# A change to a kernel

A Trainium2 kernel in raw Bass. Each change is traced through the code before it is run; then its result is given, and at the end why.

## The inputs

From the reference program:

~~~python
kernel_name = 'mk_metaformer_d1_conv_nhwc256_r2_977fab'
~~~

The reference program's inputs, by name, type and shape:

~~~text
x: float32 [4, 32, 32, 128]
L0_conv_w_offset: float32 [3, 3, 128, 27]
L0_conv_b_offset: float32 [27]
L0_conv_filt: float32 [128, 128, 3, 3]
L0_ffn_gate_w: float32 [128, 8]
L0_ffn_gate_b: float32 [8]
L0_ffn_W1: float32 [8, 128, 256]
L0_ffn_b1: float32 [8, 256]
L0_ffn_W2: float32 [8, 256, 128]
L0_ffn_b2: float32 [8, 128]
~~~

## The kernel

This version passes the check below. Parts that the changes do not touch are left out, as marked.

~~~python
from contextlib import ExitStack
import concourse.bass as bass
from concourse import mybir
F32 = mybir.dt.float32
BF16 = mybir.dt.bfloat16
I32 = mybir.dt.int32
U32 = mybir.dt.uint32
ALU = mybir.AluOpType
ACT = mybir.ActivationFunctionType
AX_X = mybir.AxisListType.X
P = 128
IMAGES, SIDE = 4, 32
C = 128
TAPS = 9
OFFS = 3 * TAPS
TILE = 4
TILES = SIDE // TILE
BANDS = IMAGES * SIDE // TILE
BPI = BANDS // IMAGES
REACH = 2
HALO = REACH + 1
WIN = TILE + 2 * HALO
Q = WIN * WIN
PADDED = SIDE + 2 * HALO
BORDER_ROWS = PADDED - 1
HATS = 2 * WIN
PARTS = 3
SLOT = PARTS * HATS
# ... lines 29 to 32 left out
EXPERTS, HID = 8, 256
HALVES = HID // P
BLOCK = 256
SUBS = BLOCK // P
REGION = P * BANDS + BLOCK
BLOCKS = (2 * P * BANDS + EXPERTS * (BLOCK - 1)) // BLOCK
ROW = C + 1
W_UP = HID + HALVES
# ... lines 41 to 46 stand in the diff
T_BLKROW = T_BLK + BLOCKS
T_COLS = T_BLKROW + BLOCKS
# ... lines 49 to 52 left out
def window_constants():
# ... lines 54 to 60 left out
    rel = np.zeros((P, TAPS, 2, WIN), np.float32)
    rel[:, :, 0, :] = (dy[:, None] + ky[None, :] + HALO)[:, :, None] - j
    rel[:, :, 1, :] = (dx[:, None] + kx[None, :] + HALO)[:, :, None] - j
    spread = np.zeros((2, PARTS, 2, WIN, 2, 2, Q), np.float32)
    q = np.arange(Q)
    for odd in range(2):
        for part in range(PARTS):
            spread[odd, part, 0, q // WIN, odd, 0, q] = 1
            spread[odd, part, 1, q % WIN, odd, 1, q] = 1
    spread = spread.reshape(2 * SLOT, 4 * Q)
# ... lines 71 to 78 left out
    table = np.concatenate([
        e, e * REGION, np.arange(P * BANDS // BLOCK) * BLOCK, np.tril(np.ones((EXPERTS, EXPERTS))).ravel(),
        np.arange(BLOCKS), np.arange(BLOCKS) * BLOCK]).astype(np.float32)
    token = np.arange(BANDS)[None, :, None] * P + p[:, None, None]
    dest = (token + np.arange(2) * (P * BANDS)).astype(np.int32)
    padding = np.zeros((P, SUBS, ROW), np.int32)
    padding[:, :, C] = 2 * P * BANDS + np.arange(SUBS) * P + p[:, None]
    return {
        "rel": rel.reshape(P, TAPS * HATS),
        "spread": spread,
# ... lines 89 to 91 left out
        "before": np.triu(np.ones((P, P), np.float32), 1),
        "table": np.broadcast_to(table, (P, T_COLS)).copy(),
        "dest": dest,
        "padding": padding,
    }
def program(nc, x_rows, x_tiles, w_offset, b_offset, filt, gate_w, gate_b, experts,
            rel, spread, fold, base, ident, before, table, dest, padding, out):
    with ExitStack() as ctx:
        def sb(name, shape, dt=F32):
            return ctx.enter_context(nc.sbuf_tensor(name, shape, dt))
        def sem(name):
            return ctx.enter_context(nc.semaphore(name))
        xpad = nc.dram_tensor("xpad", [IMAGES, PADDED, PADDED, C], F32, kind="Internal").ap()
        routed = nc.dram_tensor("routed", [EXPERTS * REGION + BLOCK, ROW], F32, kind="Internal").ap()
        result = nc.dram_tensor("result", [2 * P * BANDS + BLOCK, C], F32, kind="Internal").ap()
        rel_sb = sb("rel_sb", [P, TAPS * HATS])
        spread_f = sb("spread_f", [2 * SLOT, 4, Q])
        spread_sb = sb("spread_sb", [2 * SLOT, 4, Q], BF16)
        fold_sb = sb("fold_sb", [P, OFFS])
        ident_sb = sb("ident_sb", [P, P])
        identb_sb = sb("identb_sb", [P, P], BF16)
        before_f = sb("before_f", [P, P])
        before_sb = sb("before_sb", [P, P], BF16)
        every_sb = sb("every_sb", [P, P], BF16)
        table_sb = sb("table_sb", [P, T_COLS])
        dest_sb = sb("dest_sb", [P, BANDS, 2], I32)
        padding_sb = sb("padding_sb", [P, SUBS, ROW], I32)
        woff_sb = sb("woff_sb", [C, TAPS, 32])
        boff_sb = sb("boff_sb", [P, OFFS])
        filt_sb = sb("filt_sb", [C, TAPS, C])
        gw_sb = sb("gw_sb", [C, EXPERTS])
        gb_sb = sb("gb_sb", [P, EXPERTS])
        w_all = sb("w_all", [P, EXPERTS, WROW])
# ... lines 125 to 130 stand in the diff
        x1 = sb("x1", [P, BANDS, C])
        xnT = sb("xnT", [C, 2, SIDE + 2, SIDE + 2])
# ... lines 133 to 141 left out
        near_n = sb("near_n", [P, IMAGES])
# ... lines 143 to 150 left out
        S = sb("S", [Q, 2, TAPS * P])
        xwin = sb("xwin", [Q, 2, TILES, C])
# ... lines 153 to 171 left out
        corner = wide[:, :].rearrange("p (q k c) -> p q k c", q=4, k=TAPS)
# ... lines 173 to 182 left out
        slot = sb("slot", [P, 2, 2], U32)
        payload = sb("payload", [P, 2, 2, ROW])
        e_all = sb("e_all", [P, BANDS, EXPERTS])
        e_sum = sb("e_sum", [P, BANDS])
        share = sb("share", [P, 2, BANDS])
        count = sb("count", [1, EXPERTS])
        over_t = sb("over_t", [1, EXPERTS, P * BANDS // BLOCK])
# ... lines 190 to 194 left out
        blk_e = sb("blk_e", [1, BLOCKS])
        blk_first = sb("blk_first", [1, BLOCKS])
        blk_row = sb("blk_row", [1, BLOCKS])
        blk_i = sb("blk_i", [1, BLOCKS, 2], I32)
        pad_row = sb("pad_row", [1, EXPERTS], I32)
        w_blk = sb("w_blk", [P, RING, W_UP])
        rows_in = sb("rows_in", [P, RING, SUBS, ROW])
        to_a = sb("to_a", [P, RING, SUBS], I32)
        to_b = sb("to_b", [P, RING, SUBS], I32)
# ... lines 204 to 211 stand in the diff
        for name in (
            "settled tables_ready zeroed border_written x_in_0 x_in_1 x_in_2 x_in_3 x1_loaded experts_loaded early_loaded consts_loaded "
            "stats8 std8 rstd8 xn_ready xn_stored_first xn_stored_rest xnT_psum xnT_ready conv_psum conv_ready fold_psum "
            "offs_ready mask_ready near_ready near_psum far_ready dve_stat8 dve_hat dve_stat dve_rstd dve_slow "
            "pool_step dist_ready hat_ready hi_ready hat3_ready hatT_psum hatT_ready y_psum x_psum y_ready S_ready "
# ... lines 217 to 225 stand in the diff
        block = ctx.enter_context(nc.Block())
        def image_view(bank_ap):
# ... lines 228 to 231 left out
        def settle(eng):
            eng.sem_inc(s.settled, 1)
# ... lines 234 to 237 left out
        def block_loop(eng, step):
            for place in range(RING):
                step(0, place)
            with eng.Fori(1, TURNS - 1) as turn:
# ... lines 242 to 249 left out
        def is_last(turn, place):
            return isinstance(turn, int) and turn * RING + place == BLOCKS - 1
# ... lines 252 to 262 stand in the diff
        def at_least(eng, semaphore, value):
            if not isinstance(value, int) or value > 0:
# ... lines 265 to 270 stand in the diff
            sp.wait_ge(s.zeroed, 1)
            flat = xpad.rearrange("m r w c -> (m r w c)")
            row, edge = PADDED * C, HALO * C
            rest = HALO * row - edge
            for m in range(IMAGES):
                first = m * PADDED * row + HALO * row - edge
                sp.dma_start(flat[first:first + (SIDE + 1) * row].rearrange("(r n) -> r n", n=row)[:, 0:2 * edge],
                             zero[0:SIDE + 1, :]).then_inc(s.border_written, 16)
            for m in range(IMAGES + 1):
                lo = max(m * PADDED * row - rest, 0)
                hi = min(m * PADDED * row + rest, IMAGES * PADDED * row)
                sp.dma_start(flat[lo:hi].rearrange("(r n) -> r n", r=BORDER_ROWS), zero[:, 0:(hi - lo) // BORDER_ROWS]
                             ).then_inc(s.border_written, 16)
            for m in range(IMAGES):
                sp.wait_ge(s.xn_ready, m + 1)
                rows = xpad[m, HALO:HALO + SIDE, HALO:HALO + SIDE, :].rearrange("(b r) w c -> r w b c", r=TILE)
# ... lines 287 to 292 stand in the diff
                at_least(sp, s.samp_psum, 3 * (b - 1))
                for t in range(TILES):
                    sp.dma_start(xwin[:, par, t, :], xpad[image, bass.ds(row, WIN), TILE * t:TILE * t + WIN, :]
                                 ).then_inc((s.win_even, s.win_odd)[par], 16)
# ... lines 297 to 299 left out
            sp.wait_ge(s.xn_stored_rest, 16 * TILE * (IMAGES - 1))
            sp.wait_ge(s.consts_loaded, 16 * N_CONSTS)
            sp.dma_start(routed[EXPERTS * REGION:, :].rearrange("(j p) w -> p j w", p=P),
                         padding_sb[:, :, :].bitcast(F32)).then_inc(s.idle_written, 16)
            def load_experts(e):
                sp.dma_start(w_all[:, bass.ds(e, 2), :], experts[:, bass.ds(e, 2), :]).then_inc(s.experts_loaded, 16)
            load_experts(0)
            flag = is_far(sp)
            with sp.If(flag):
                with sp.Fori(0, BANDS) as b:
                    sp.wait_ge(s.base_free, b + 1)
                    sp.dma_start(base_sb[:, :], base[b]).then_inc(s.base_loaded, 16)
                with sp.Fori(1, IMAGES) as m:
                    load_experts(m * 2)
            with sp.Else():
                for b in range(2, BPI):
                    load_windows(b, b % 2, 0, TILE * b)
                with sp.Fori(1, IMAGES) as m:
# ... lines 318 to 328 stand in the diff
                at_least(sp, s.rowsT_psum, i - 2)
                at_least(sp, s.to_ready, i - 2)
                sp.dma_start(rows_in[:, slot, :, :], routed[bass.ds(row, BLOCK), :].rearrange("(j p) w -> p j w", p=P)
                             ).then_inc(rows_arrived[slot], 16)
            sp.wait_ge(s.idle_written, 16)
# ... lines 334 to 339 stand in the diff
                for place in range(RING):
                    load_rows(turn, place)
            for slot in range(RING):
# ... lines 343 to 364 stand in the diff
            nc.gpsimd.memset(woff_sb[:, :, :], 0.0).then_inc(s.zeroed, 1)
            nc.gpsimd.memset(xnT[:, :, :, :], 0.0).then_inc(s.zeroed, 1)
            nc.gpsimd.memset(eps_c[:, :], LN_C_EPS).then_inc(s.zeroed, 1)
            nc.gpsimd.memset(eps_t[:, :], LN_T_EPS).then_inc(s.zeroed, 1)
            nc.gpsimd.memset(ones[:, :], 1.0).then_inc(s.zeroed, 1)
            nc.gpsimd.memset(mask[:, :, :, :], 1.0).then_inc(s.zeroed, 1)
            nc.gpsimd.memset(hat3[:, :, TAPS, :], 0.0).then_inc(s.zeroed, 1)
            nc.gpsimd.memset(every_sb[:, :], 1.0).then_inc(s.zeroed, 1)
            nc.gpsimd.memset(seen[:, 0, :], 0.0).then_inc(s.zeroed, 1)
            pool.wait_ge(s.consts_loaded, 16 * N_CONSTS)
            nc.gpsimd.tensor_copy(spread_sb[:, :, :], spread_f[:, :, :]).then_inc(s.tables_ready, 1)
            nc.gpsimd.tensor_copy(identb_sb[:, :], ident_sb[:, :]).then_inc(s.tables_ready, 1)
            nc.gpsimd.tensor_copy(before_sb[:, :], before_f[:, :]).then_inc(s.tables_ready, 1)
            def distances(b, par):
                o = offs[:, b, 0:2 * TAPS].rearrange("p (yx k one) -> p k yx one", yx=2, one=1)
                d = dist[:, par, :].rearrange("p (k yx j) -> p k yx j", k=TAPS, yx=2)
                r = rel_sb[:, :].rearrange("p (k yx j) -> p k yx j", k=TAPS, yx=2)
                nc.gpsimd.tensor_tensor(d, o.broadcast_to([P, TAPS, 2, WIN]), r, ALU.add
# ... lines 383 to 392 left out
            def pack(b, par):
                pool.wait_ge(s.xn2_ready, b + 1)
                settle(pool)
                at_least(pool, (s.scat_even, s.scat_odd)[par], (b // 2) * 32 if isinstance(b, int) else (b - par) * 16)
                if not isinstance(b, int):
                    settle(pool)
                nc.gpsimd.tensor_copy(payload[:, par, :, 0:C], xn2[:, par, :].unsqueeze(1).broadcast_to([P, 2, C])
                                      ).then_inc(s.payload_ready, 1)
                nc.gpsimd.tensor_copy(payload[:, par, :, C:C + 1].bitcast(I32), dest_sb[:, b, :].unsqueeze(2)
                                      ).then_inc(s.payload_ready, 1)
            def scatter(b, par):
# ... lines 404 to 407 left out
                for c2 in range(2):
                    nc.gpsimd.indirect_dma_start(
                        routed, bass.IndirectOffsetOnAxis(slot[:, par, c2:c2 + 1], 0), payload[:, par, c2, :], None
# ... lines 411 to 416 left out
            pool.wait_ge(s.offs_ready, IMAGES)
            flag = is_far(pool)
            with pool.If(flag):
                def gather(b, par):
                    pool.wait_ge(s.idx_ready, b + 1)
                    settle(pool)
                    for c4 in range(4):
                        for k in range(TAPS):
                            nc.gpsimd.indirect_dma_start(
                                corner[:, c4, k, :], None, xpad.rearrange("m r w c -> (m r w) c"),
                                bass.IndirectOffsetOnAxis(idx[:, c4, k:k + 1], 0)).then_inc(s.gathered, 16)
# ... lines 428 to 431 left out
                with pool.Fori(1, BANDS // 2) as i:
                    gather(i * 2, 0)
                    gather(i * 2 + 1, 1)
            with pool.Else():
# ... lines 436 to 448 left out
                with pool.Fori(0, PAIRS_OF_BANDS) as i:
# ... lines 450 to 453 left out
                scatter(BANDS - 3, 1)
                pack(BANDS - 2, 0)
# ... lines 456 to 461 stand in the diff
                settle(pool)
                for j in range(SUBS):
                    nc.gpsimd.indirect_dma_start(
                        result, bass.IndirectOffsetOnAxis(to_b[:, slot, j:j + 1].bitcast(U32), 0), y[:, slot, j, :],
                        None, bounds_check=2 * P * BANDS - 1, oob_is_err=False
                    ).then_inc(sent[slot], 16)
            with pool.Fori(0, TURNS) as turn:
                for place in range(RING):
                    send(turn, place)
        @block.scalar
# ... lines 472 to 494 stand in the diff
                nc.scalar.activation(sd8[:, bands], mv8[:, bands, 1], ACT.Sqrt, bias=eps_c[:, :]).then_inc(s.std8, 1)
            def evacuate_xnT(m):
                at_least(act, s.conv_psum, (m - 1) * 2)
                for h in range(2):
                    act.wait_ge(s.xnT_psum, m * 2 + h + 1)
                    nc.scalar.activation(xnT[:, m % 2, 1 + 16 * h:17 + 16 * h, 1:1 + SIDE], image_view(bank[h][:, :]),
                                         ACT.Copy).then_inc(s.xnT_ready, 1)
            def evacuate_conv(m, h):
                at_least(act, s.fold_psum, m * 2 + h - 1)
                act.wait_ge(s.conv_psum, m * 2 + h + 1)
                for b in range(4):
                    nc.scalar.activation(
                        conv_sb[:, h, b * P:(b + 1) * P].rearrange("g (t dy dx) -> g t dy dx", t=TILES, dy=TILE),
                        bank[2 + h][:, b * P:(b + 1) * P].rearrange("g (dy t dx) -> g t dy dx", dy=TILE, t=TILES),
                        ACT.Copy).then_inc(s.conv_ready, 1)
# ... lines 510 to 513 left out
            act.wait_ge(s.zeroed, N_CLEARED)
            std_image(0)
# ... lines 516 to 526 stand in the diff
            def hi_part(b, par):
                act.wait_ge(s.hat_ready, b + 1)
                nc.scalar.activation(hat3[:, par, 0:TAPS, 0:HATS],
                                     hat[:, par, :].rearrange("p (k h) -> p k h", k=TAPS),
                                     ACT.Copy).then_inc(s.hi_ready, 1)
            def evacuate_hatT(b):
                act.wait_ge(s.hatT_psum, b + 1)
                nc.scalar.activation(hatT[:, :, :],
                                     bank4b[0:2 * SLOT, 0:PAIRS * P].rearrange("r (i t) -> r i t", i=PAIRS),
                                     ACT.Copy).then_inc(s.hatT_ready, 1)
            def copy_y(b, par, u):
                act.wait_ge(s.y_psum, b * 3 + u + 1)
                at_least(act, s.S_ready, b * 3 + u - 1)
                slot, n = (par + u) % 2, UNITS[u]
                nc.scalar.activation(ysp[:, slot, 0:n], bank[slot][0:Q, 0:n], ACT.Copy).then_inc(s.y_ready, 1)
            def sample_view(par, g):
                t0 = sum(GROUPS[:g])
                return samp[:, par, :, :].rearrange("c k (t p) -> c t k p", t=TILES)[:, t0:t0 + GROUPS[g]]
            def evacuate_samples(b, par, g):
                at_least(act, s.e_psum, b - 1)
                act.wait_ge(s.samp_psum, b * 3 + g + 1)
                nc.scalar.activation(
                    sample_view(par, g),
                    bank[5 + (par + g) % 2][:, 0:GROUPS[g] * TAPS * TT].rearrange(
                        "c (t k p) -> c t k p", k=TAPS, p=TT), ACT.Copy).then_inc(s.samp_act, 1)
# ... lines 552 to 555 left out
            def evacuate_tokens(b, par):
                act.wait_ge(s.t_psum, b + 1)
                nc.scalar.activation(xn2T[:, par, :], bank[4][:, 0:P], ACT.Copy).then_inc(s.xn2T_ready, 1)
# ... lines 559 to 561 left out
            for m in range(1, IMAGES):
                mask_image(m)
            flag = is_far(act)
            with act.If(flag):
                with act.Fori(0, BANDS // 2) as i:
                    for par in range(2):
                        b = i * 2 + par
                        for k in range(TAPS):
                            act.wait_ge(s.g_psum, b * TAPS + k + 1)
                            nc.scalar.activation(samp[:, par, k, :], bank[k % 2][:, 0:P], ACT.Copy
# ... lines 572 to 574 left out
            with act.Else():
# ... lines 576 to 592 left out
                with act.Fori(0, PAIRS_OF_BANDS) as i:
                    step(i * 2 + HEAD, 0)
                    step(i * 2 + HEAD + 1, 1)
                for b in range(TAIL, BANDS):
                    step(b, b % 2)
# ... lines 598 to 605 stand in the diff
                e = expert_of(act, i)
                at_least(act, s.h_ready, (i - 2) * HALVES)
                act.dma_start(w_blk[:, slot, :], w_all[:, e, 0:W_UP]).then_inc(w_arrived[slot], 16)
            def evacuate_rows(turn, place):
                i, slot, uses = block_at(turn, place)
                act.wait_ge(s.rowsT_psum, i + 1)
                at_least(act, s.h_psum, i - 2)
                nc.scalar.activation(rowsT[:, slot, :], bank[slot][:, 0:BLOCK], ACT.Copy).then_inc(s.rowsT_ready, 1)
            def gelu(turn, place):
                i, slot, uses = block_at(turn, place)
                act.wait_ge(s.h_psum, i + 1)
                at_least(act, s.y_psum2, i - 2)
                for h in range(HALVES):
                    nc.scalar.activation(hid[:, slot, h, :], bank[3 + slot][:, h * BLOCK:(h + 1) * BLOCK], ACT.Gelu,
# ... lines 620 to 625 left out
                    load_weights(turn + 1, place)
            act.wait_ge(s.experts_loaded, 16 * (EXPERTS // 2))
# ... lines 628 to 635 stand in the diff
                dve.wait_ge(x_arrived[m], 16)
                bands = range(m * BPI, (m + 1) * BPI)
# ... lines 638 to 643 left out
            def normalise_image(m):
# ... lines 645 to 648 left out
                for b in bands:
                    last = nc.vector.tensor_scalar(x_nat[:, b, :], x_nat[:, b, :], mv8[:, b, 0:1],
                                                   rs8[:, b:b + 1], ALU.subtract, ALU.mult)
                last.then_inc(s.xn_ready, 1)
            def offsets_image(m):
                dve.wait_ge(s.fold_psum, m * 2 + 2)
                bands = slice(m * BPI, (m + 1) * BPI)
                nc.vector.tensor_tensor(
                    offs[:, bands, :], bank[5][:, 0:BPI * OFFS].rearrange("p (b o) -> p b o", o=OFFS),
                    boff_sb[:, :].unsqueeze(1).broadcast_to([P, BPI, OFFS]), ALU.add).then_inc(s.offs_ready, 1)
# ... lines 659 to 662 left out
                nc.vector.tensor_tensor(within.rearrange("p (b o) -> p b o", b=BPI), o, o, ALU.mult
                                        ).then_inc(s.near_ready, 1)
                dve.wait_ge(s.near_ready, 3 * m + 1)
                nc.vector.tensor_scalar(within, within, float(REACH * REACH), None, ALU.is_le
                                        ).then_inc(s.near_ready, 1)
                dve.wait_ge(s.near_ready, 3 * m + 2)
                nc.vector.tensor_reduce(near_n[:, m:m + 1], within, AX_X, ALU.add).then_inc(s.near_ready, 1)
            def hats(b, par):
                dve.wait_ge(s.dist_ready, b + 1)
                nc.vector.scalar_tensor_tensor(tent[:, par, :], dist[:, par, :], -1.0, dist[:, par, :],
                                               ALU.mult, ALU.max).then_inc(s.dve_hat, 1)
                dve.wait_ge(s.dve_hat, b * 2 + 1)
                nc.vector.tensor_scalar(tent[:, par, :], tent[:, par, :], -1.0, 0.0, ALU.add, ALU.min
                                        ).then_inc(s.dve_hat, 1)
                dve.wait_ge(s.dve_hat, b * 2 + 2)
                nc.vector.tensor_tensor(
                    hat[:, par, :].rearrange("p (k j) -> p k j", j=WIN),
                    tent[:, par, :].rearrange("p (k j) -> p k j", j=WIN),
                    mask[:, b, :, :].rearrange("p k yx -> p (k yx)").unsqueeze(2).broadcast_to([P, 2 * TAPS, WIN]),
                    ALU.mult).then_inc(s.hat_ready, 1)
            def multiply(b, par, u):
                at_least(dve, s.samp_psum, (b - 1) * 3)
# ... lines 685 to 687 left out
                nc.vector.tensor_tensor(S[:, par, c0:c0 + n], ysp[:, slot, 0:n], bank[2 + slot][0:Q, 0:n],
                                        ALU.mult).then_inc(s.S_ready, 1)
            def samples(b, par):
                at_least(dve, s.e_psum, b - 1)
# ... lines 692 to 697 left out
            def residual(b, par):
                dve.wait_ge(s.e_psum, b + 1)
                nc.vector.tensor_tensor(x1[:, b, :], x1[:, b, :], bank[7][:, 0:C], ALU.add).then_inc(s.x1_ready, 1)
# ... lines 701 to 706 left out
            def normalise(b, par):
# ... lines 708 to 712 left out
                nc.vector.tensor_scalar(xn2[:, par, :], x1[:, b, :], mv1[:, par, 0:1], rs1[:, par:par + 1],
                                        ALU.subtract, ALU.mult).then_inc(s.xn2_ready, 1)
# ... lines 715 to 719 left out
            def choose(b, par):
# ... lines 721 to 728 left out
                nc.vector.tensor_tensor(
                    chosen[:, par, :, :], table_sb[:, T_RANK:T_RANK + EXPERTS].unsqueeze(1).broadcast_to([P, 2, EXPERTS]),
                    topi[:, par, 0:2].unsqueeze(2).broadcast_to([P, 2, EXPERTS]), ALU.is_equal).then_inc(s.route, 1)
# ... lines 732 to 738 left out
            def place_rows(b, par):
                dve.wait_ge(s.place_psum, b + 1)
                nc.vector.tensor_tensor(place[:, :], bank[7][:, 256:256 + EXPERTS],
                                        table_sb[:, T_REGION:T_REGION + EXPERTS], ALU.add).then_inc(s.place_ready, 1)
# ... lines 743 to 751 left out
                nc.vector.tensor_reduce(slot_f[:, :], placed[:, :, :], AX_X, ALU.add).then_inc(s.slot_f_ready, 1)
# ... lines 753 to 757 left out
            dve.wait_ge(s.early_loaded, 16 * 4)
# ... lines 759 to 768 left out
            dve.wait_ge(s.mask_ready, IMAGES)
            dve.wait_ge(s.consts_loaded, 16 * N_CONSTS)
            dve.wait_ge(s.x1_loaded, 16)
            flag = is_far(dve)
            with dve.If(flag):
                def gathered_band(b, par):
# ... lines 775 to 804 left out
                    for c4 in range(1, 4):
                        for k in range(TAPS):
                            link(nc.vector.scalar_tensor_tensor(gsum[:, k, :], corner[:, c4, k, :],
                                                                cw[:, c4, k:k + 1], gsum[:, k, :],
                                                                ALU.mult, ALU.add))
# ... lines 810 to 820 left out
                with dve.Fori(1, BANDS // 2) as i:
                    gathered_band(i * 2, 0)
                    gathered_band(i * 2 + 1, 1)
            with dve.Else():
# ... lines 825 to 844 left out
                with dve.Fori(0, PAIRS_OF_BANDS) as i:
# ... lines 846 to 858 left out
            def then(ins):
                ins.then_inc(s.plan_step, 1)
                m[0] += 1
                dve.wait_ge(s.plan_step, m[0])
            def row_of(first, n):
                return table_sb[0:1, first:first + n]
# ... lines 865 to 870 stand in the diff
            then(nc.vector.tensor_reduce(nblk[:, :], over_t[:, :, :], AX_X, ALU.add))
            then(nc.vector.tensor_tensor(tri_t[:, :, :], nblk[:, :].unsqueeze(1).broadcast_to([1, EXPERTS, EXPERTS]),
                                         row_of(T_TRI, EXPERTS * EXPERTS).rearrange("o (a b) -> o a b", a=EXPERTS),
                                         ALU.mult))
            then(nc.vector.tensor_reduce(upto[:, :], tri_t[:, :, :], AX_X, ALU.add))
            then(nc.vector.tensor_tensor(past[:, :, :], row_of(T_BLK, BLOCKS).unsqueeze(2).broadcast_to([1, BLOCKS, EXPERTS]),
                                         upto[:, :].unsqueeze(1).broadcast_to([1, BLOCKS, EXPERTS]), ALU.is_ge))
            then(nc.vector.tensor_reduce(blk_e[:, :], past[:, :, :], AX_X, ALU.add))
            then(nc.vector.tensor_tensor(past_n[:, :, :], past[:, :, :],
                                         nblk[:, :].unsqueeze(1).broadcast_to([1, BLOCKS, EXPERTS]), ALU.mult))
            then(nc.vector.tensor_reduce(blk_first[:, :], past_n[:, :, :], AX_X, ALU.add))
            then(nc.vector.scalar_tensor_tensor(blk_row[:, :], blk_first[:, :], -float(BLOCK), row_of(T_BLKROW, BLOCKS),
                                                ALU.mult, ALU.add))
# ... lines 884 to 891 stand in the diff
                                    top_all[:, :, 0:1].broadcast_to([P, BANDS, EXPERTS]), ALU.subtract
                                    ).then_inc(s.exp_in, 1)
            dve.wait_ge(s.exp_out, 1)
            nc.vector.tensor_reduce(e_sum[:, :], e_all[:, :, :], AX_X, ALU.add).then_inc(s.share_step, 1)
            dve.wait_ge(s.share_step, 1)
            nc.vector.reciprocal(share[:, 0, :], e_sum[:, :]).then_inc(s.share_step, 1)
            dve.wait_ge(s.share_step, 2)
            nc.vector.tensor_tensor(share[:, 1, :], e_all[:, :, 1], share[:, 0, :], ALU.mult).then_inc(s.share_step, 1)
            def keep_dest(turn, place):
                i, slot, uses = block_at(turn, place)
                dve.wait_ge(rows_arrived[slot], uses * 16 + 16)
                at_least(dve, s.y_done, i - 2)
# ... lines 904 to 907 left out
            def finish(turn, place):
                i, slot, uses = block_at(turn, place)
                e = expert_of(dve, i)
                dve.wait_ge(s.y_psum2, i + 1)
                at_least(dve, sent[slot], uses * (16 * SUBS))
                b2_row = w_all[:, e, WROW - C:].unsqueeze(1).broadcast_to([P, SUBS, C])
                nc.vector.tensor_tensor(y[:, slot, :, :], bank[slot][:, BLOCK:2 * BLOCK].rearrange(
                    "p (j c) -> p j c", c=C), b2_row, ALU.add).then_inc(s.y_ready2, 1)
# ... lines 916 to 922 left out
            dve.wait_ge(s.experts_loaded, 16 * (EXPERTS // 2))
            keep_dest(0, 0)
# ... lines 925 to 948 stand in the diff
            pe.wait_ge(s.zeroed, N_CLEARED)
            def transpose_image(m):
                pe.wait_ge(s.xn_ready, m + 1)
                at_least(pe, s.xnT_ready, m * 2)
# ... lines 953 to 957 left out
            def convolve(m, h):
                pe.wait_ge(s.xnT_ready, m * 2 + 2)
                at_least(pe, s.conv_ready, (m * 2 + h - 1) * 4)
# ... lines 961 to 967 left out
            def fold_groups(m, h):
                pe.wait_ge(s.conv_ready, (m * 2 + h + 1) * 4)
                if h == 0:
                    at_least(pe, s.offs_ready, m)
# ... lines 972 to 977 left out
            for m in range(IMAGES):
# ... lines 979 to 981 left out
                if m + 1 < IMAGES:
# ... lines 983 to 985 left out
            fold_groups(IMAGES - 1, 1)
            pe.wait_ge(s.near_ready, 3 * IMAGES)
            for m in range(IMAGES):
                last = nc.tensor.matmul(bank[6][0:1, 0:1], near_n[:, m:m + 1], ones[:, :],
                                        start=(m == 0), stop=(m == IMAGES - 1))
# ... lines 991 to 1000 left out
            def spread_hats(b, par, u):
# ... lines 1002 to 1004 left out
                at_least(pe, s.y_ready, b * 3 + u - 1)
                nc.tensor.matmul(bank[slot][0:Q, 0:n], spread_sb[:, 2 * odd, :], moving,
                                 start=True, stop=True).then_inc(s.y_psum, 1)
                at_least(pe, s.S_ready, b * 3 + u - 1)
# ... lines 1009 to 1011 left out
            def sample(b, par, loads, g):
                if g == 0:
                    pe.wait_ge(s.S_ready, b * 3 + 3)
                    pe.wait_ge((s.win_even, s.win_odd)[par], loads * (16 * TILES))
                    at_least(pe, s.samp_act, b * 2)
                elif g == 1:
                    at_least(pe, s.samp_dve, b)
                else:
                    pe.wait_ge(s.samp_act, b * 2 + 1)
                weights = S[:, par, :].rearrange("q (k t p) -> q t k p", k=TAPS, t=TILES)
# ... lines 1022 to 1027 left out
            def project(b, par, taps, order):
                if taps[0] == 0:
                    at_least(pe, s.x1_ready, b)
                    at_least(pe, s.place_ready, b - 1)
                for j in taps:
                    last = nc.tensor.matmul(bank[7][:, 0:C], samp[:, par, j, :], filt_sb[:, order[j], :],
# ... lines 1034 to 1042 left out
            def gate(b, par):
                pe.wait_ge(s.xn2T_ready, b + 1)
                nc.tensor.matmul(bank[4][:, 0:EXPERTS], xn2T[:, par, :], gw_sb[:, :],
# ... lines 1046 to 1052 left out
            pe.wait_ge(s.consts_loaded, 16 * N_CONSTS)
            pe.wait_ge(s.tables_ready, 3)
# ... lines 1055 to 1060 stand in the diff
                        pe.wait_ge(s.gsum_ready, b + 1)
                        for k in range(TAPS):
# ... lines 1063 to 1067 left out
                        for j in range(TAPS):
                            last = nc.tensor.matmul(bank[7][:, 0:C], samp[:, par, j, :], filt_sb[:, j, :],
# ... lines 1070 to 1074 left out
            with pe.Else():
# ... lines 1076 to 1099 left out
                with pe.Fori(0, PAIRS_OF_BANDS) as i:
# ... lines 1101 to 1116 left out
            nc.tensor.matmul(bank[6][:, 0:EXPERTS], every_sb[:, :], seen[:, 0, :], start=True, stop=True
                             ).then_inc(s.count_psum, 1)
            def transpose_rows(turn, place):
                i, slot, uses = block_at(turn, place)
                pe.wait_ge(rows_arrived[slot], uses * 16 + 16)
# ... lines 1122 to 1125 left out
            def up(turn, place):
                i, slot, uses = block_at(turn, place)
                pe.wait_ge(w_arrived[slot], uses * 16 + 16)
# ... lines 1129 to 1134 left out
            def down(turn, place):
                i, slot, uses = block_at(turn, place)
# ... lines 1137 to 1190 left out
~~~

## The check

Each version is built for the chip and then run in the instruction-level simulator with its race detector on. The run must end, and the outputs must be finite and agree with the reference within bounds. A version can fail by a data race, a semaphore race, a deadlock, NaN or inf, wrong values, a read of memory that it has not written, or a refusal by the build. The simulator fills memory that was never written with NaN and refuses most reads of bytes that still belong to an earlier tile. The race detector takes semaphore waits and drains, with what follows from them, as order. Queue order serves between TensorE's matmuls and transposes, except in the row-tile case below; on another engine it does not order a compute instruction's write after an earlier compute instruction's read, whatever the distance. It also counts as data races, when nothing orders them, two engines on one PSUM bank and 32-partition quadrant, reads included; two matmuls from different row tiles of one tiling mode into one bank and quadrant; and two Pool instructions in which different Q7 cores both read or both write the same 16 partitions, the cores being counted from each operand's start partition. A wait on an engine's compute instruction covers its earlier compute instructions. Most reads of SBUF or PSUM bytes last written under another tensor's name are refused, padding included.

## Change 1, to the kernel above

~~~diff
--- before.py
+++ after.py
@@ -41,6 +41,7 @@
 WROW = W_UP + HALVES * C + C
 RING = 3
 GB = 4
+BACK = 4
 T_RANK, T_REGION, T_THRESH = 0, EXPERTS, 2 * EXPERTS
 T_TRI = T_THRESH + P * BANDS // BLOCK
 T_BLK = T_TRI + EXPERTS * EXPERTS
@@ -125,6 +126,7 @@
         eps_c = sb("eps_c", [P, 1])
         eps_t = sb("eps_t", [P, 1])
         ones = sb("ones", [P, 1])
+        warm = sb("warm", [P, 1])
         zero = sb("zero", [BORDER_ROWS, 2 * HALO * C])
         wide = sb("wide", [P, 4 * TAPS * C])
         x_nat = wide[:, 0:BANDS * C].rearrange("p (b c) -> p b c", c=C)
@@ -204,8 +206,8 @@
         rowsT = sb("rowsT", [C, RING, BLOCK])
         hid = sb("hid", [P, RING, HALVES, BLOCK])
         y = sb("y", [P, RING, SUBS, C])
-        y_back = sb("y_back", [P, 2, 2, GB, C])
-        res = sb("res", [P, 2, GB, C])
+        y_back = wide[:, 0:BACK * 2 * GB * C].rearrange("p (r c2 b c) -> p r c2 b c", r=BACK, c2=2, b=GB)
+        res = sb("res", [P, BACK, GB, C])
         bank = [ctx.enter_context(nc.psum_tensor(f"bank{n}", [P, 512], F32)) for n in range(8)]
         bank4b = bank[4][:, :].bitcast(BF16)
         S_ = {}
@@ -217,9 +219,9 @@
             "win_even win_odd samp_psum samp_act samp_dve e_psum x1_ready std1_ready mean1_ready xn2_ready "
             "t_psum xn2T_ready l_psum base_free base_loaded idx_ready gathered gsum_ready g_psum samp_slow "
             "route stashed place_psum place_ready placed_ready slot_f_ready slot_ready payload_ready scat_even scat_odd "
-            "exp_in exp_out share_step count_psum plan_step plan_ready idle_written pads_written "
+            "exp_in exp_out warmed share_step count_psum plan_step pad_ready plan_ready idle_written pads_written "
             "w_in_0 w_in_1 w_in_2 rows_in_0 rows_in_1 rows_in_2 rowsT_psum rowsT_ready h_psum h_ready y_psum2 y_ready2 to_ready y_done "
-            "back_even back_odd sent_0 sent_1 sent_2 res_step stored_even stored_odd"
+            "back_0 back_1 back_2 back_3 sent_0 sent_1 sent_2 scaled res_step res_ready stored_0 stored_1 stored_2 stored_3"
         ).split():
             S_[name] = sem(name)
         s = type("Sems", (), S_)
@@ -252,11 +254,19 @@
         w_arrived = (s.w_in_0, s.w_in_1, s.w_in_2)
         rows_arrived = (s.rows_in_0, s.rows_in_1, s.rows_in_2)
         sent = (s.sent_0, s.sent_1, s.sent_2)
+        back_arrived = (s.back_0, s.back_1, s.back_2, s.back_3)
+        stored = (s.stored_0, s.stored_1, s.stored_2, s.stored_3)
         def expert_of(eng, i):
             return eng.value_load(blk_i[0:1, i, 1:2], min_val=0, max_val=EXPERTS - 1)
         x_arrived = (s.x_in_0, s.x_in_1, s.x_in_2, s.x_in_3)
         def image_rows(m):
             return x_nat[:, m * BPI:(m + 1) * BPI, :]
+        def rows_of(ap, n):
+            return ap.rearrange("(one o) -> one o", one=1).broadcast_to([P, n])
+        def write_padding(eng, e):
+            row = eng.value_load(pad_row[0:1, e:e + 1], min_val=e * REGION, max_val=e * REGION + P * BANDS)
+            eng.dma_start(routed[bass.ds(row, BLOCK), :].rearrange("(j p) w -> p j w", p=P),
+                          padding_sb[:, :, :].bitcast(F32)).then_inc(s.pads_written, 16)
         def is_far(eng):
             eng.wait_ge(s.far_ready, 1)
             return eng.value_load(far[0:1, 0:1], min_val=0, max_val=1)
@@ -265,6 +275,18 @@
                 eng.wait_ge(semaphore, value)
         @block.sync
         def _(sp):
+            def load(dst, src):
+                sp.dma_start(dst, src).then_inc(s.consts_loaded, 16)
+            def load_consts():
+                load(rel_sb[:, :], rel)
+                load(spread_f[:, :, :], spread.rearrange("r (f q) -> r f q", f=4))
+                load(before_f[:, :], before)
+                load(table_sb[:, :], table)
+                load(dest_sb[:, :, :], dest)
+                load(padding_sb[:, :, :], padding)
+                load(filt_sb[:, :, :], filt)
+                load(gw_sb[:, :], gate_w)
+                load(gb_sb[:, :], rows_of(gate_b, EXPERTS))
             for m in range(IMAGES):
                 sp.dma_start(image_rows(m), x_rows[m * BPI:(m + 1) * BPI].rearrange("b p c -> p b c")
                              ).then_inc(x_arrived[m], 16)
@@ -287,6 +309,8 @@
                 for r in range(TILE):
                     sp.dma_start(rows[r], image_rows(m)[SIDE * r:SIDE * (r + 1)]
                                  ).then_inc(s.xn_stored_first if m == 0 else s.xn_stored_rest, 16)
+                if m == 0:
+                    load_consts()
             sp.wait_ge(s.border_written, 16 * (2 * IMAGES + 1))
             sp.wait_ge(s.xn_stored_first, 16 * TILE)
             def load_windows(b, par, image, row):
@@ -318,11 +342,9 @@
                     load_experts(m * 2)
                     for r in range(BPI):
                         load_windows(m * BPI + r, r % 2, m, TILE * r)
-            sp.wait_ge(s.plan_ready, 1)
-            for e in range(EXPERTS):
-                row = sp.value_load(pad_row[0:1, e:e + 1], min_val=e * REGION, max_val=e * REGION + P * BANDS)
-                sp.dma_start(routed[bass.ds(row, BLOCK), :].rearrange("(j p) w -> p j w", p=P),
-                             padding_sb[:, :, :].bitcast(F32)).then_inc(s.pads_written, 16)
+            sp.wait_ge(s.pad_ready, 1)
+            for e in range(0, 3):
+                write_padding(sp, e)
             def load_rows(turn, place):
                 i, slot, uses = block_at(turn, place)
                 row = sp.value_load(blk_i[0:1, i, 0:1], min_val=0, max_val=EXPERTS * REGION)
@@ -334,6 +356,7 @@
             sp.wait_ge(s.pads_written, 16 * EXPERTS)
             sp.wait_ge(s.scat_even, 32 * (BANDS // 2))
             sp.wait_ge(s.scat_odd, 32 * (BANDS // 2))
+            sp.wait_ge(s.plan_ready, 1)
             for place in range(RING):
                 load_rows(0, place)
             with sp.Fori(1, TURNS) as turn:
@@ -343,22 +366,18 @@
                 sp.wait_ge(sent[slot], 16 * SUBS * TURNS)
             back = result[0:2 * P * BANDS, :].rearrange("(c g b p) d -> c g p b d", c=2, b=GB, p=P)
             out_v = out.rearrange("(g b) p c -> g p b c", b=GB)
-            def load_back(g, par):
+            def load_back(g):
                 for c2 in range(2):
-                    sp.dma_start(y_back[:, par, c2, :, :], back[c2, g]).then_inc((s.back_even, s.back_odd)[par], 16)
-            def store_out(g, par):
-                sp.wait_ge(s.res_step, (g + 1) * (2 * GB))
-                sp.dma_start(out_v[g], res[:, par, :, :]).then_inc((s.stored_even, s.stored_odd)[par], 16)
-            load_back(0, 0)
-            load_back(1, 1)
-            with sp.Fori(0, BANDS // GB // 2 - 1) as i:
-                for par in range(2):
-                    store_out(i * 2 + par, par)
-                    load_back(i * 2 + par + 2, par)
-            for par in range(2):
-                store_out(BANDS // GB - 2 + par, par)
-            sp.wait_ge(s.stored_even, 16 * (BANDS // GB // 2))
-            sp.wait_ge(s.stored_odd, 16 * (BANDS // GB // 2))
+                    sp.dma_start(y_back[:, g % BACK, c2], back[c2, g]).then_inc(back_arrived[g % BACK], 16)
+            for g in range(BACK):
+                load_back(g)
+            for g in range(BANDS // GB):
+                sp.wait_ge(s.res_ready, g + 1)
+                sp.dma_start(out_v[g], res[:, g % BACK, :, :]).then_inc(stored[g % BACK], 16)
+                if g + BACK < BANDS // GB:
+                    load_back(g + BACK)
+            for slot in range(BACK):
+                sp.wait_ge(stored[slot], 16 * (BANDS // GB // BACK))
         @block.gpsimd
         def _(pool):
             nc.gpsimd.memset(zero[:, :], 0.0).then_inc(s.zeroed, 1)
@@ -456,6 +475,9 @@
                 scatter(BANDS - 2, 0)
                 pack(BANDS - 1, 1)
                 scatter(BANDS - 1, 1)
+            pool.wait_ge(s.pad_ready, 1)
+            for e in range(6, EXPERTS):
+                write_padding(pool, e)
             def send(turn, place):
                 i, slot, uses = block_at(turn, place)
                 pool.wait_ge(s.y_done, i + 1)
@@ -472,23 +494,12 @@
         def _(act):
             def load(dst, src, loaded):
                 act.dma_start(dst, src).then_inc(loaded, 16)
-            def rows_of(ap, n):
-                return ap.rearrange("(one o) -> one o", one=1).broadcast_to([P, n])
-            early, late = s.early_loaded, s.consts_loaded
+            early = s.early_loaded
             load(ident_sb[:, :], ident, early)
             act.wait_ge(s.zeroed, 2)
             load(woff_sb[:, :, 0:OFFS], w_offset.rearrange("a b c o -> c (a b) o"), early)
             load(boff_sb[:, :], rows_of(b_offset, OFFS), early)
             load(fold_sb[:, :], fold, early)
-            load(rel_sb[:, :], rel, late)
-            load(spread_f[:, :, :], spread.rearrange("r (f q) -> r f q", f=4), late)
-            load(before_f[:, :], before, late)
-            load(table_sb[:, :], table, late)
-            load(dest_sb[:, :, :], dest, late)
-            load(padding_sb[:, :, :], padding, late)
-            load(filt_sb[:, :, :], filt, late)
-            load(gw_sb[:, :], gate_w, late)
-            load(gb_sb[:, :], rows_of(gate_b, EXPERTS), late)
             def std_image(m):
                 act.wait_ge(s.stats8, m * BPI + BPI)
                 bands = slice(m * BPI, (m + 1) * BPI)
@@ -516,11 +527,11 @@
             evacuate_xnT(0)
             std_image(1)
             for m in range(IMAGES):
+                if m + 2 < IMAGES:
+                    std_image(m + 2)
                 evacuate_conv(m, 0)
                 if m + 1 < IMAGES:
                     evacuate_xnT(m + 1)
-                if m + 2 < IMAGES:
-                    std_image(m + 2)
                 evacuate_conv(m, 1)
                 if m == IMAGES - 2:
                     mask_image(0)
@@ -598,8 +609,9 @@
                 evacuate_tokens(BANDS - 2, 0)
                 std_band(BANDS - 1, 1)
                 evacuate_tokens(BANDS - 1, 1)
-            act.wait_ge(s.exp_in, 1)
-            nc.scalar.activation(e_all[:, :, :], e_all[:, :, :], ACT.Exp).then_inc(s.exp_out, 1)
+            act.wait_ge(s.pad_ready, 1)
+            for e in range(3, 6):
+                write_padding(act, e)
             def load_weights(turn, place):
                 i, slot, uses = block_at(turn, place)
                 at_least(act, s.h_psum, i - 2)
@@ -628,8 +640,18 @@
             act.wait_ge(s.plan_ready, 1)
             for place in range(RING):
                 load_weights(0, place)
+            act.wait_ge(s.exp_in, 1)
+            nc.scalar.activation(e_all[:, :, :], e_all[:, :, :], ACT.Exp).then_inc(s.exp_out, 1)
+            nc.scalar.activation(warm[:, :], ones[:, :], ACT.Gelu).then_inc(s.warmed, 1)
             evacuate_rows(0, 0)
             block_loop(act, block_step)
+            act.wait_ge(s.share_step, 3)
+            for g in range(BANDS // GB):
+                act.wait_ge(back_arrived[g % BACK], 32 * (g // BACK + 1))
+                for j in range(GB):
+                    second = y_back[:, g % BACK, 1, j, :]
+                    nc.scalar.activation(second, second, ACT.Copy, scale=share[:, 1, g * GB + j:g * GB + j + 1]
+                                         ).then_inc(s.scaled, 1)
         @block.vector
         def _(dve):
             def stats_image(m):
@@ -865,6 +887,8 @@
             n_thr = P * BANDS // BLOCK
             dve.wait_ge(s.count_psum, 1)
             then(nc.vector.tensor_copy(count[:, :], bank[6][0:1, 0:EXPERTS]))
+            nc.vector.tensor_tensor(pad_row[:, :], count[:, :], row_of(T_REGION, EXPERTS), ALU.add
+                                    ).then_inc(s.pad_ready, 1)
             then(nc.vector.tensor_tensor(over_t[:, :, :], count[:, :].unsqueeze(2).broadcast_to([1, EXPERTS, n_thr]),
                                          row_of(T_THRESH, n_thr).unsqueeze(1).broadcast_to([1, EXPERTS, n_thr]),
                                          ALU.is_gt))
@@ -884,8 +908,7 @@
             then(nc.vector.scalar_tensor_tensor(blk_row[:, :], blk_e[:, :], float(REGION), blk_row[:, :],
                                                 ALU.mult, ALU.add))
             then(nc.vector.tensor_scalar(blk_i[:, :, 0], blk_row[:, :], float(EXPERTS * REGION), None, ALU.min))
-            then(nc.vector.tensor_scalar(blk_i[:, :, 1], blk_e[:, :], float(EXPERTS - 1), None, ALU.min))
-            nc.vector.tensor_tensor(pad_row[:, :], count[:, :], row_of(T_REGION, EXPERTS), ALU.add
+            nc.vector.tensor_scalar(blk_i[:, :, 1], blk_e[:, :], float(EXPERTS - 1), None, ALU.min
                                     ).then_inc(s.plan_ready, 1)
             dve.wait_ge(s.stashed, BANDS)
             nc.vector.tensor_tensor(e_all[:, :, :], top_all[:, :, :],
@@ -925,24 +948,18 @@
             block_loop(dve, block_step)
             finish(TURNS - 1, RING - 1)
             dve.wait_ge(s.share_step, 3)
-            def combine(g, par, first):
-                dve.wait_ge((s.back_even, s.back_odd)[par], g * 16 + (32 - 16 * par))
-                if not first:
-                    dve.wait_ge((s.stored_even, s.stored_odd)[par], g * 8 - 8 * par)
+            for g in range(BANDS // GB):
+                group_slot, uses = g % BACK, g // BACK
+                dve.wait_ge(back_arrived[group_slot], 32 * (uses + 1))
+                at_least(dve, stored[group_slot], 16 * uses)
                 for j in range(GB):
                     b = g * GB + j
-                    nc.vector.scalar_tensor_tensor(res[:, par, j, :], y_back[:, par, 0, j, :], share[:, 0, bass.ds(b, 1)],
+                    nc.vector.scalar_tensor_tensor(res[:, group_slot, j, :], y_back[:, group_slot, 0, j, :], share[:, 0, b:b + 1],
                                                    x1[:, b, :], ALU.mult, ALU.add).then_inc(s.res_step, 1)
-                dve.wait_ge(s.res_step, g * (2 * GB) + GB)
-                for j in range(GB):
-                    b = g * GB + j
-                    nc.vector.scalar_tensor_tensor(res[:, par, j, :], y_back[:, par, 1, j, :], share[:, 1, bass.ds(b, 1)],
-                                                   res[:, par, j, :], ALU.mult, ALU.add).then_inc(s.res_step, 1)
-            combine(0, 0, True)
-            combine(1, 1, True)
-            with dve.Fori(1, BANDS // GB // 2) as i:
-                combine(i * 2, 0, False)
-                combine(i * 2 + 1, 1, False)
+                dve.wait_ge(s.res_step, g * GB + GB)
+                dve.wait_ge(s.scaled, g * GB + GB)
+                nc.vector.tensor_tensor(res[:, group_slot, :, :], res[:, group_slot, :, :], y_back[:, group_slot, 1, :, :], ALU.add
+                                        ).then_inc(s.res_ready, 1)
         @block.tensor
         def _(pe):
             pe.wait_ge(s.early_loaded, 16 * 4)
@@ -1055,6 +1072,8 @@
             transpose_hats(0, 0)
             flag = is_far(pe)
             with pe.If(flag):
+                pe.wait_ge(s.win_even, 16 * TILES)
+                pe.wait_ge(s.win_odd, 16 * TILES)
                 with pe.Fori(0, BANDS // 2) as i:
                     for par in range(2):
                         b = i * 2 + par
~~~

### Trace

**Step 1. The hunks in order.**
- `BACK = 4`; `warm` [P,1]; `y_back` becomes a view of `wide`; `res` goes to 4 slots.
- Semaphores: `warmed`, `pad_ready`, `scaled` and `res_ready` are new; `back_0..3` and `stored_0..3` replace the even/odd pairs.
- Helper `rows_of` moves to block level, and `write_padding` is new there.
- SP: nine constant loads, issued after image 0's stores; padding for experts 0-2 after `pad_ready`; `plan_ready` waited on later; new load-back/store loop.
- Pool: padding for experts 6-7. ACT: constants removed, `std_image(m + 2)` earlier, padding for 3-5, Exp later, a Gelu into `warm`, a scaling loop at the end.
- DVE: `pad_row` earlier, last `blk_i` write carries `plan_ready`, new combine. PE: two window waits in the far branch.

**Step 2. Shape and space of the view.** BANDS = 4·32/4 = 32. `wide` has 4·9·128 = 4608 floats per partition. `y_back` takes 4·2·4·128 = 4096, so it fits. The old `y_back` took 8192 bytes and goes; `res` grows from 4096 to 8192 bytes. Net use falls by about 4 KiB, with only `warm` added. All views carry the name `wide`, so no read crosses tensor names.

**Step 3. Can load-back overwrite live bytes of `wide`?** The older users are `x_nat` and, in the far branch, `corner`. SP reads `x_nat` in its stores and later waits `xn_stored_first` at 16·TILE and `xn_stored_rest` at 16·TILE·3, so those reads have ended. PE and DVE uses precede the expert blocks: SP waits `sent[slot]` at `16 * SUBS * TURNS`, Pool's sends wait `y_done`, and DVE's `finish` waits `y_psum2` from PE. A wait on an engine's compute instruction covers its earlier compute instructions. The far branch's gathers are consumed by DVE before that chain. The first load-back is therefore ordered after every old use.

**Step 4. The combine ring.** There are 8 groups; slot g % 4.
- g=0: two DMAs put `back_0` at 32. ACT waits 32 and DVE waits 32·1. ACT scales half 1 in place, with `scaled` reaching 4; DVE reads half 0, different bytes, into `res[0]`, with `res_step` 4. DVE then waits `res_step` 4 and `scaled` 4, adds, and `res_ready` is 1.
- SP waits `res_ready` 1, stores `res[0]`, then `load_back(4)`. By then DVE has read both halves and ACT has finished its writes.
- g=4: `back_0` must reach 64 for both readers. DVE waits `stored[0]` 16 before rewriting `res[0]`.
- g=7: `back_3` 64, `res_step` 32, `scaled` 32, `res_ready` 8; no further load. The closing waits want 16·2 on each `stored`, matching two stores.

Can increments of the second load meet the first wait? `load_back(4)` follows `res_ready` 1, which follows both engines' first waits. `stored[0]`'s second increment follows `res_ready` 5, after DVE's wait for 16. The counts separate properly.

**Step 5. Operands of the new arithmetic.** `scale=share[:, 1, ...]` is a [128,1] fp32 pointer, which the Trainium skill, on the ScalarE page, allows per partition. ACT waits `share_step` 3, the increment on the multiply that writes `share[:, 1, :]`. Does half 0's scalar have cover? DVE waits 3 as well. The sum is share0·y0 + x1 + share1·y1, the same as before. `y_back[:, g % BACK, c2]` is [P, GB, C], as is `back[c2, g]`.

**Step 6. Constants from SP.** Could their lateness close a cycle? SP reaches them after `xn_ready` 1. That needs DVE statistics and ACT's `std_image(0)`, which needs `zeroed` N_CLEARED. Pool's printed memsets all come before its `consts_loaded` wait. `normalise_image(0)` is in DVE's part before its own `consts_loaded` wait, and `early_loaded` is still fed by ACT's four loads. PE's printed `consts_loaded` wait is after the image loop. Nine loads replace nine, so 16·N_CONSTS still fits. ACT has no printed use of these tables ahead of a chain through DVE or Pool.

**Step 7. `std_image(m + 2)` earlier.** Does ACT now stall before `evacuate_conv(m, 0)` on statistics that need it? For m=0 ACT waits `stats8` 24. The DVE order is left out, but the earlier ACT order put std 2 before `evacuate_conv(0, 1)`; `offsets_image(0)` needs `fold_psum` 2, which needs that evacuation, so statistics 2 already preceded offsets 0. For m=1, statistics 3 may follow offsets 0. That needs fold(0,1), fed by conv(0,1), already evacuated. `convolve(1, 0)` needs `conv_ready` 4 and `convolve(1, 1)` needs 8, both from image 0. No printed dependence reaches `evacuate_conv(1, 0)`.

**Step 8. The plan.** `then(...)` on `count` waits before `pad_row` is computed, and `pad_ready` rides on that write. `pad_row` is I32 as before. All three engines wait `pad_ready` before their `value_load`. DVE waited `consts_loaded` earlier, so `padding_sb` is loaded for ACT too. `blk_i[:, :, 0]` has its own `then` wait and `blk_i[:, :, 1]` carries `plan_ready`; SP waits it before `load_rows`, ACT before `load_weights`. 3+3+2 DMAs reach SP's 16·EXPERTS.

**Step 9. Padding against scatters in DRAM.** Expert e's padding occupies e·REGION+count to +255, past the scattered rows and, with REGION = 4096+256, inside its region. Writers in three queues touch distinct rows. SP's `pads_written`, `scat_even` and `scat_odd` waits precede the row loads.

**Step 10. Exp later on ACT.** ACT now waits `pad_ready`, `plan_ready`, loads weights for blocks 0-2 (thresholds zero or below, so no wait), then waits `exp_in`. DVE raises `exp_in` after the plan and `stashed`, without needing those loads, and blocks on `exp_out` only then. The Gelu reads `ones`, covered by ACT's `zeroed` wait, and nothing reads `warm`.

**Step 11. PE's far waits.** Each wants 64, one window load per parity. The printed near-branch loads start at band 2; the initial calls stand in omitted lines. They fall before SP's branch if bands 0 and 1 are preloaded, as `range(2, BPI)` implies.

**Step 12. Weighing.** No fault follows from the printed lines. The riskiest new access is load-back into `wide`; the `sent` waits close its first use and `res_ready` its reuse. Remaining doubt lies with omitted orders in the image phase and `pads_written` being raised from both Pool and HWDGE queues. The forecast is a pass.

Verdict before the run: it passes the check (chance of passing: 84 in 100).

### Result

The version failed with a data race.

~~~text
RaceCondition: Single-core race (core 0)
READ(ident_sb) without proper synchronization with prior op WRITE(ident_sb) that updates early_loaded to 16, but this READ only waited on early_loaded >= 0. The prior op is SDMA packets on HWDGE queue of Activation (qActDynamicHW) engines 0,1,2,3,4,5,6,7,8,9,10,11,12,13,14,15 (#0 on engine 0).
Prior Instruction I-1711 : ACT DMACopy out=[dt.float32@ident_sb_set:[[128, 128], [1, 128]]] in=[dt.float32@in_ident_set:[[128, 128], [1, 128]]] queue=qActDynamicHW mode=Copy oob_is_err=True cce_op=AluOpType.bypass single_packet=False ant_dge_precooked=True  update:S[early_loaded]+=16
Current Instruction I-819 :  PL TensorCopy out=[dt.bfloat16@identb_sb_set:[[128, 128], [1, 128]]] in=[dt.float32@ident_sb_set:[[128, 128], [1, 128]]]  update:S[tables_ready]++1
~~~

## Trying a fix

The message pairs ACT's load of `ident_sb`, which raises `early_loaded` by 16, with Pool's copy of it into `identb_sb`, made with no wait on `early_loaded`. Pool waits only for `consts_loaded` at `16 * N_CONSTS`. Before the change ACT issued those constants after `ident` on its own queue, and their semaphore writes on the same engines landed after the earlier data. Change 1 moved them to SP's `load_consts()`, which follows `xn_ready` 1, so their count no longer vouches for ACT's load. Pool needs its own wait for the full `early_loaded` total, 64: four DMAs share the count, so 16 would not single out `ident`. Moving the constants back would undo the change. PE and DVE already wait for `16 * 4`; no other printed Pool line reads an early table.

~~~diff
--- before.py
+++ after.py
@@ -393,4 +393,5 @@
             pool.wait_ge(s.consts_loaded, 16 * N_CONSTS)
             nc.gpsimd.tensor_copy(spread_sb[:, :, :], spread_f[:, :, :]).then_inc(s.tables_ready, 1)
+            pool.wait_ge(s.early_loaded, 16 * 4)
             nc.gpsimd.tensor_copy(identb_sb[:, :], ident_sb[:, :]).then_inc(s.tables_ready, 1)
             nc.gpsimd.tensor_copy(before_sb[:, :], before_f[:, :]).then_inc(s.tables_ready, 1)
~~~

The wait counts all four ACT loads, so the write of `ident_sb` is complete before Pool reads it. No cycle appears: ACT's loads need only `zeroed` 2, which Pool's memsets supply earlier, and nothing raises `early_loaded` after 64. The remaining risk is a second fault hidden by this early stop, most likely in the reuse of `wide` or an omitted read that leaned on ACT's queue. The printed waits cover both, so a pass is likely. Chance of passing: 84 in 100.

The patched version stopped with an error in the simulator.

~~~text
RuntimeError: Attempt to update semaphore #183 pads_written in software dma but it must start at 0 and instead its value is 32
~~~

### A second try, on top of the first

The run got past the first fault: the read of `ident_sb` is no longer reported, and another fault that it hid now shows. Pool's padding stores are software DMAs, and the first one raises `pads_written`, semaphore #183, when it already holds 32. The simulator requires 0 there. All three engines share the count through `write_padding`: SP writes experts 0 to 2, ACT 3 to 5, Pool 6 and 7, each adding 16, so the 32 is two stores of SP or ACT. The change set this off with `write_padding(pool, e)`. The Trainium skill, on the DMA page, asks for a dedicated semaphore that is 0 at first DMA use. Each engine gets its own, and SP waits for 48, 48 and 32.

~~~diff
--- before.py
+++ after.py
@@ -220,5 +220,5 @@
             "t_psum xn2T_ready l_psum base_free base_loaded idx_ready gathered gsum_ready g_psum samp_slow "
             "route stashed place_psum place_ready placed_ready slot_f_ready slot_ready payload_ready scat_even scat_odd "
-            "exp_in exp_out warmed share_step count_psum plan_step pad_ready plan_ready idle_written pads_written "
+            "exp_in exp_out warmed share_step count_psum plan_step pad_ready plan_ready idle_written pads_written pads_act pads_pool "
             "w_in_0 w_in_1 w_in_2 rows_in_0 rows_in_1 rows_in_2 rowsT_psum rowsT_ready h_psum h_ready y_psum2 y_ready2 to_ready y_done "
             "back_0 back_1 back_2 back_3 sent_0 sent_1 sent_2 scaled res_step res_ready stored_0 stored_1 stored_2 stored_3"
@@ -264,8 +264,8 @@
         def rows_of(ap, n):
             return ap.rearrange("(one o) -> one o", one=1).broadcast_to([P, n])
-        def write_padding(eng, e):
+        def write_padding(eng, e, written):
             row = eng.value_load(pad_row[0:1, e:e + 1], min_val=e * REGION, max_val=e * REGION + P * BANDS)
             eng.dma_start(routed[bass.ds(row, BLOCK), :].rearrange("(j p) w -> p j w", p=P),
-                          padding_sb[:, :, :].bitcast(F32)).then_inc(s.pads_written, 16)
+                          padding_sb[:, :, :].bitcast(F32)).then_inc(written, 16)
         def is_far(eng):
             eng.wait_ge(s.far_ready, 1)
@@ -345,5 +345,5 @@
             sp.wait_ge(s.pad_ready, 1)
             for e in range(0, 3):
-                write_padding(sp, e)
+                write_padding(sp, e, s.pads_written)
             def load_rows(turn, place):
                 i, slot, uses = block_at(turn, place)
@@ -354,5 +354,7 @@
                              ).then_inc(rows_arrived[slot], 16)
             sp.wait_ge(s.idle_written, 16)
-            sp.wait_ge(s.pads_written, 16 * EXPERTS)
+            sp.wait_ge(s.pads_written, 16 * 3)
+            sp.wait_ge(s.pads_act, 16 * 3)
+            sp.wait_ge(s.pads_pool, 16 * 2)
             sp.wait_ge(s.scat_even, 32 * (BANDS // 2))
             sp.wait_ge(s.scat_odd, 32 * (BANDS // 2))
@@ -479,5 +481,5 @@
             pool.wait_ge(s.pad_ready, 1)
             for e in range(6, EXPERTS):
-                write_padding(pool, e)
+                write_padding(pool, e, s.pads_pool)
             def send(turn, place):
                 i, slot, uses = block_at(turn, place)
@@ -613,5 +615,5 @@
             act.wait_ge(s.pad_ready, 1)
             for e in range(3, 6):
-                write_padding(act, e)
+                write_padding(act, e, s.pads_act)
             def load_weights(turn, place):
                 i, slot, uses = block_at(turn, place)
~~~

Pool's first padding store now meets a count of 0, and the three waits total the same eight stores before any row load. Two more semaphores are needed; with `pads_written` at #183 and 28 names listed after it, the total should stay below 256. No wait precedes the stores it counts, so no deadlock follows. The remaining risk lies in the later expert and load-back phases, which this run did not show to be clean. Chance of passing: 84 in 100.

The patched version passed the check.

The run confirms both waits and counts together (the patched version was not run on a chip). It cures the race on `ident_sb` and the refusal of Pool's padding count, and takes no part of the change back. It costs two semaphores. No message called for the separate `pads_act`. In the first forecast, "The printed waits cover both" claims too much: printed waits cannot vouch for an omitted read.

## Why change 1 failed

The rule of the first fault comes from the message, and the DMA page agrees: a completion semaphore is the order an author has, and an unchanged count covers only what its present issuer's queue and waits bring with it. Before the change the cover came from ACT's rings: the constants' semaphore writes were strongly ordered behind the earlier data. Ring order alone does not order a read after an earlier write.

The second rule is the simulator's: a semaphore that a software DMA raises must be at 0 when that DMA first uses it. The old code met it because SP alone raised the padding count. What a chip would do with the shared count was not shown.

Nothing printed forces ACT's ring to drain before SP's. A chip could read a stale identity, though ident's early issue makes that improbable (not run).

The trace in hindsight. Step 6 went wrong. It asked whether moving the constants could "close a cycle", counted "Nine loads replace nine", and noted that "`early_loaded` is still fed by ACT's four loads". It did not ask which readers relied on the constants sharing ACT's queue with the early loads. The list in `load_consts` has no `ident_sb`, and Pool's printed waits had no `early_loaded`, while PE and DVE print that wait.

Step 12 named the second fault as a doubt, `pads_written` raised from both Pool and the HWDGE queues, and then forecast a pass. Step 8 had summed the eight stores to `16 * EXPERTS` without asking which kinds of queue raise the count; the sum is right, but the simulator refused Pool's share. Step 12's "No fault follows from the printed lines" is false, since the copy with no wait of its own and the shared padding count both stand in printed lines.

Step 11 also miscounted: `TILES` is 32 // 4 = 8, so each wait on `16 * TILES` wants 128, not 64. That is still one window load per parity, and it has no part in either failure. The patched version passed with those waits unchanged.

To carry over. When a change moves DMA loads to another issuing queue, list every reader that waits on their semaphore, and check that each buffer it reads is loaded under that semaphore or is ordered before the read in another way, such as a wait of its own. Order that rested only on earlier loads on the old queue is lost with the move. When a change spreads DMAs over several queues, check that a semaphore which a software DMA raises is at 0 at its first use there. A semaphore that no other queue raises, with a wait of its own, meets this simply.
